# Decoder layer with self-attention, cross-attention and expert-choice mixture of experts

A Trainium2 kernel in raw Bass, and a series of changes to it. Each change is traced through the code, then its result is given.

The attention part runs 32 jobs (16 batches of self-attention, then 16 of cross-attention) as a software pipeline: slot n scores job n, transposes and mixes job n - 1, and projects job n - 2. Four slots form a step k, and each step but the last also prepares a later group of four batches: the vector engine computes `stats` and `first_guess`, Pool refines `rs` in `newton`, the vector engine runs `normalise` into `normed4`, and PE and Act turn it into `normed4_t`. PE writes PSUM, the vector engine and Act empty it, Pool builds `keys_bd` and `values`, and SP moves data. The tail computes router logits per group, picks 32 tokens per expert in each batch, gathers them, runs the experts and scatters the results. All order between engines comes from counting semaphores; `drain()` orders dependent instructions within the vector engine and Pool.

## The inputs

The reference program's inputs, by name, type and shape:

~~~text
x: float32 [16, 128, 128]
ctx_1024: float32 [16, 128, 128]
L0_attn_Wq: float32 [128, 128]
L0_attn_bq: float32 [128]
L0_attn_Wk: float32 [128, 128]
L0_attn_bk: float32 [128]
L0_attn_Wv: float32 [128, 128]
L0_attn_bv: float32 [128]
L0_attn_Wo: float32 [128, 128]
L0_attn_bo: float32 [128]
L0_xattn_Wq: float32 [128, 128]
L0_xattn_Wk: float32 [128, 128]
L0_xattn_Wv: float32 [128, 128]
L0_xattn_bv: float32 [128]
L0_xattn_Wo: float32 [128, 128]
L0_xattn_bo: float32 [128]
L0_ffn_router_w1: float32 [128, 128]
L0_ffn_router_w2: float32 [128, 16]
L0_ffn_w1: float32 [16, 128, 256]
L0_ffn_w2: float32 [16, 128, 256]
L0_ffn_w3: float32 [16, 256, 128]
~~~

## The kernel

This version passes the check below. Parts that the changes do not touch are left out, as marked.

~~~python
import numpy as np
import concourse.bass as bass
from concourse import mybir
from contextlib import ExitStack
B, S, D = 16, 128, 128
H, HD = 16, 8
E, CAP, F = 16, 32, 256
HT = 4
NG = B // HT
MT = F // 128
EPS = 1e-5
SCALE = HD ** -0.5
MASKED = -1e30
RSQRT_MAGIC = 1597463007
NEWTON = 3
LOW_BITS = 12
C_ID, C_IOTA = 0, 128
C_END = C_IOTA + CAP
WQ, WK, WV, WO, XQ, XK, XV, XO, RW1 = range(9)
BV, BO, XBV, XBO = range(4)
def constants():
    c = np.zeros((128, C_END), np.float32)
    c[:, C_ID:C_ID + 128] = np.eye(128)
    p = np.arange(128)
    c[:, C_IOTA:C_IOTA + CAP] = np.arange(1, CAP + 1)
    own = np.zeros((128, HT), np.float32)
    own[p, (p // HD) % HT] = 1.0
    q, k = p[:, None], p[None, :]
    causal = np.where(k <= q, 0.0, MASKED)
    strict = np.where((k < q) | ((q == 0) & (k == 0)), 0.0, MASKED)
    return np.concatenate([c, own], 1), np.stack([np.eye(128), causal, strict], 1).astype(np.float32)
def decoder_kernel(nc, x, ctx_t, consts, masks, weights, bias_cols, bias_rows, rw2, expert_w, scratch, out):
    f32, f32r, bf16, i32 = mybir.dt.float32, mybir.dt.float32r, mybir.dt.bfloat16, mybir.dt.int32
    ALU, ACT, AX = mybir.AluOpType, mybir.ActivationFunctionType, mybir.AxisListType
    ctx = ExitStack()
    with ctx:
        def sb(name, shape, dt=f32):
            return ctx.enter_context(nc.sbuf_tensor(name, shape, dt))
        def ps(name, shape):
            return ctx.enter_context(nc.psum_tensor(name, shape, f32))
        def sem(name):
            return ctx.enter_context(nc.semaphore(name))
# ... lines 43 to 50 left out
        k_stack = late[:, 0:4096].rearrange("p (r g b t) -> p r g b t", r=2, g=4, b=HT)
        work = sb("work", [128, 8192])
        cst = sb("cst", [128, C_END + HT])
        maskf = sb("maskf", [128, 3, 128])
        ident = cst[:, C_ID:C_ID + 128]
        iota = cst[:, C_IOTA:C_IOTA + CAP]
        own = cst[:, C_END:C_END + HT]
        ident_b = sb("ident_b", [128, 128], bf16)
        mask_b = [sb(f"mask_b{i}", [128, HT, 128], bf16) for i in range(2)]
        wt = sb("wt", [128, 9, 128])
        wo_own = [sb(f"wo_own{i}", [128, HT, 128]) for i in range(2)]
        bcol = sb("bcol", [128, 2])
        bq_scaled = sb("bq_scaled", [128, 1])
        brow = sb("brow", [128, 4, 128])
        table_in = sb("table_in", [128, 1])
        table_out = sb("table_out", [128, 6])
        rw2p = sb("rw2p", [128, 32])
        keys_bd = [sb(f"keys_bd{r}", [128, 4, HT, 128], f32r) for r in range(2)]
        values = [sb(f"values{r}", [128, 128]) for r in range(2)]
        probs = [work[:, 4096 + 1024 * u:5120 + 1024 * u].rearrange("p (h k) -> p h k", h=8) for u in (0, 1)]
        probs_t = [work[:, 6144 + 512 * i:6656 + 512 * i] for i in range(4)]
        neg_max = [sb(f"neg_max{u}", [128, 8]) for u in range(2)]
        sums = [sb(f"sums{r}", [128, H]) for r in range(2)]
        rec_small = sb("rec_small", [128, H])
        rec = [sb(f"rec{r}", [128, H, HD]) for r in range(2)]
        rec_t = [sb(f"rec_t{r}", [128, 128]) for r in range(2)]
        heads = [sb(f"heads{r}", [128, HT, 128]) for r in range(2)]
        bn6 = sb("bn6", [128, B, 6])
        mv = sb("mv", [128, B, 2])
        var = sb("var", [128, B])
        rs = sb("rs", [128, B])
# ... lines 82 to 91 left out
        def by_group(area, i):
            return area[:, 512 * i:512 * i + 512].rearrange("p (g t) -> p g t", g=NG)
# ... lines 94 to 140 left out
        s_v = sem("s_v")
        s_scored = sem("s_scored")
        s_maxed = sem("s_maxed")
        s_exped = sem("s_exped")
        s_rec = sem("s_rec")
        s_rec_turned = sem("s_rec_turned")
        s_rec_copied = sem("s_rec_copied")
        s_turned = sem("s_turned")
        s_turn_copied = sem("s_turn_copied")
        s_turn3_copied = sem("s_turn3_copied")
        s_mixed = sem("s_mixed")
        s_heads = sem("s_heads")
        s_projected = sem("s_projected")
        s_added = sem("s_added")
        s_norm = sem("s_norm")
        s_norm3 = sem("s_norm3")
        s_norm_t = sem("s_norm_t")
        s_norm_tc = sem("s_norm_tc")
        s_hid = sem("s_hid")
        s_hid_s = sem("s_hid_s")
        s_logits = sem("s_logits")
        s_lmax = sem("s_lmax")
        s_lexp = sem("s_lexp")
        s_place = sem("s_place")
        s_place_t = sem("s_place_t")
        s_place_c = sem("s_place_c")
        s_sel = sem("s_sel")
        s_selw = sem("s_selw")
        s_gathered = sem("s_gathered")
        s_gat_copied = sem("s_gat_copied")
        s_scat = sem("s_scat")
        s_scat_copied = sem("s_scat_copied")
        s_w = [sem(f"s_w{r}") for r in range(4)]
        s_gate = sem("s_gate")
        s_value = sem("s_value")
        s_silu = sem("s_silu")
        s_act = sem("s_act")
        s_y = sem("s_y")
        s_yc = sem("s_yc")
        s_yd = [sem(f"s_yd{r}") for r in range(2)]
        s_comb = sem("s_comb")
        s_fin = sem("s_fin")
        s_out = sem("s_out")
        COMBINE_BANKS = (6, 7, 0, 1, 2, 3, 4, 5)
        turn_bank = (None, banks[1], banks[2], banks[4])
        hidden_bank = (banks[3], banks[1], banks[2], banks[5])
        logit_bank = (banks[0], banks[0], banks[0], banks[6])
        STACKED = 16 * 4
        CONSTS = 16 * 6
        block = ctx.enter_context(nc.Block())
        JOBS = 2 * B
        PREPS = JOBS // HT
        def at_least(n, least):
            return not isinstance(n, int) or n >= least
        def steps(engine, step, slot):
            step(0)
            with engine.Fori(1, 3) as k:
                step(k, SELF)
            step(3)
            step(4)
            with engine.Fori(5, 7) as k:
                step(k, CROSS)
            step(7)
            slot(JOBS, 0, PREPS)
            slot(JOBS + 1, 1, PREPS)
        SELF, CROSS = 0, 1
        KEYS, QUERIES, VALUES, TURN = range(4)
        def kind_of(n, kind):
            return kind if not isinstance(n, int) else SELF if n < B else CROSS
        def has_next(k):
            return not isinstance(k, int) or k < PREPS - 1
        def next_kind(k, kind):
            return kind if not isinstance(k, int) else SELF if k + 1 < NG else CROSS
        def batches_of(q, kind):
            return (q if kind == SELF else q - NG) * HT
        def batches_ahead(k, kind):
            return (k + 2) % NG * HT if isinstance(k, int) else ((2 if kind == SELF else 6) - k) * (B - HT)
        def parity(k, kind):
            return k % 2 if isinstance(k, int) else k * -1 + (2 if kind == SELF else 6)
        def next_parity(k, kind):
            return (k + 1) % 2 if isinstance(k, int) else k - (1 if kind == SELF else 5)
        def newton(vector, engine, cols):
            v, y, w = var[:, cols], rs[:, cols], tmp[:, cols]
            for i in range(NEWTON):
                if i > 0:
                    engine.drain()
                vector.tensor_tensor(w, y, y, ALU.mult)
                engine.drain()
                vector.tensor_tensor(w, w, v, ALU.mult)
                engine.drain()
                vector.tensor_scalar(w, w, -0.5, 1.5, ALU.mult, ALU.add)
                engine.drain()
                last = vector.tensor_tensor(y, y, w, ALU.mult)
            return last
        @block.sync
        def _(sp):
            for g in range(NG):
                sp.dma_start(resid[:, HT * g:HT * g + HT, :],
                             x[HT * g:HT * g + HT].rearrange("b s d -> s b d")).then_inc(s_x[g], 16)
                if g == 0:
                    sp.dma_start(cst[:], consts).then_inc(s_const, 16)
                    sp.dma_start(wt[:], weights).then_inc(s_const, 16)
                    sp.dma_start(maskf[:], masks).then_inc(s_const, 16)
                    sp.dma_start(bcol[:], bias_cols).then_inc(s_const, 16)
                    sp.dma_start(brow[:], bias_rows).then_inc(s_const, 16)
            sp.wait_ge(s_pool_const, 1)
            sp.dma_start(rw2p[:, 0:E], rw2).then_inc(s_const, 16)
            sp.dma_start(ctx_all, ctx_t).then_inc(s_ctx, 16)
            def write_parts(q, i):
                sp.wait_ge(s_split, q * 2 + i + 1)
                sp.dma_start(scratch[i], (k_parts, q_parts)[i]).then_inc((s_k_written, s_q_written)[i], 16)
            def stack_keys(q, r):
                if at_least(q, 2):
                    sp.wait_ge(s_keys, q * 4 - 4)
                sp.wait_ge(s_k_written, q * 16 + 16)
                for s in range(4):
                    sp.dma_start(k_stack[32 * s:32 * s + 32, r].rearrange("p g b t -> p g (b t)"),
                                 scratch[KEYS, :, (0, 1, 0, 1)[s], :].rearrange("(g p) t -> p g t", g=4)).then_inc(s_k_stack, 16)
            def stack_queries(q):
                sp.wait_ge(s_q_written, q * 16 + 16)
                for b in range(HT):
                    if at_least(q, 1):
                        sp.wait_ge(s_scored, (q * 4 + b) * 2 - 6)
                    for s in range(4):
                        sp.dma_start(q_stack[b][32 * s:32 * s + 32],
                                     scratch[QUERIES, :, (0, 0, 1, 1)[s], 128 * b:128 * b + 128]
                                     .rearrange("(g p) t -> p g t", g=4)).then_inc(s_q_stack[b], 16)
            def stack(q, r):
                write_parts(q, KEYS)
                stack_keys(q, r)
                write_parts(q, QUERIES)
                stack_queries(q)
# ... lines 273 to 280 left out
            def load(e, e4):
                sp.dma_start(ws[e4][:], expert_w[e]).then_inc(s_w[e4], 16)
            def spread(m, e4):
                sp.wait_ge(s_yc, m * 4 + e4 + 1)
                for b4 in range(HT):
                    dst = exp_out_g[CAP * e4:CAP * e4 + CAP, :, b4, m, :]
                    sp.dma_start(dst, y_s[e4 % 2][CAP * b4:CAP * b4 + CAP, :, :]).then_inc(s_yd[e4 % 2], 16)
# ... lines 288 to 302 left out
        def _(pe):
            pe.wait_ge(s_const, CONSTS)
            def piece(q, i, kind, bank):
# ... lines 306 to 315 left out
                elif i == KEYS:
                    if kind == CROSS:
                        pe.wait_ge(s_ctx4, q - NG + 1)
                    else:
                        pe.wait_ge(s_n4c, q + 1)
                    nc.tensor.matmul(bank, wt[:, wk, :], source[:], start=True, stop=True).then_inc(s_kp, 1)
                else:
                    for b in range(HT):
# ... lines 324 to 329 left out
            def score(n, b, u, kind):
                if at_least(n, 1):
                    pe.wait_ge(s_exped, n * 2 + u - 1)
                elif u == 0:
                    pe.wait_ge(s_qk_out, 2)
# ... lines 335 to 343 left out
            def turn(n, g):
                if g % 2 == 0:
                    pe.wait_ge(s_exped, n * 2 + g // 2 + 1)
                if g >= 2:
                    pe.wait_ge(s_turn_copied, n * 3 + g - 1)
                elif at_least(n, 1):
                    pe.wait_ge((s_turn_copied, s_turn3_copied)[g], (n * 3, n)[g])
                for j in range(HT):
                    last = nc.tensor.transpose(turn_p[g % 2][:, j, :], probs[g // 2][:, HT * (g % 2) + j, :], ident)
                last.then_inc(s_turned, 1)
            def mix(n, r, g):
                if g == 0:
                    pe.wait_ge(s_v, n + 1)
                    if at_least(n, 1):
                        pe.wait_ge(s_added, n)
                if g < 3:
                    pe.wait_ge(s_turn_copied, n * 3 + g + 1)
                else:
                    pe.wait_ge(s_turn3_copied, n + 1)
                rows = slice(32 * g, 32 * g + 32)
                last = nc.tensor.matmul(heads_p[rows], values[r][:, rows], probs_t[g], start=True, stop=True)
                if g == 3:
                    last.then_inc(s_mixed, 1)
            def turn_rec(n, r, b, k):
                pe.wait_ge(s_rec, n + 1)
                if b == 0 and not (isinstance(k, int) and k == PREPS):
                    pe.wait_ge(s_n4c, k + 2)
                elif not has_next(k):
                    pe.wait_ge(s_rec_copied, n)
                elif b == VALUES + 1:
                    pe.wait_ge(s_v_out, k + 2)
                else:
                    pe.wait_ge(s_qk_out, k * 2 + 2 + b)
                nc.tensor.transpose(aux_p[:, 0, :], rec[r][:].rearrange("p h i -> p (h i)"), ident).then_inc(s_rec_turned, 1)
            def project(n, r, kind):
                pe.wait_ge(s_heads, n + 1)
                for j in range(HT):
                    last = nc.tensor.matmul(heads_p[:, 0, :], heads[r][:, j, :], wo_own[kind][:, j, :],
                                            start=(j == 0), stop=(j == HT - 1))
                last.then_inc(s_projected, 1)
            def slot(n, b, k, kind=None):
                r = b % 2
                has, has1, has2 = not isinstance(n, int) or n < JOBS, at_least(n, 1) and (not isinstance(n, int) or n <= JOBS), at_least(n, 2)
                if has:
                    score(n, b, 0, kind_of(n, kind))
                if has2:
                    project(n - 2, r, kind_of(n - 2 if isinstance(n, int) else n, kind))
                if has1:
                    turn(n - 1, 0)
                    turn(n - 1, 1)
                    turn_rec(n - 1, 1 - r, b, k)
                if has:
                    score(n, b, 1, kind_of(n, kind))
                if has1:
                    mix(n - 1, 1 - r, 0)
                    mix(n - 1, 1 - r, 1)
                    turn(n - 1, 2)
                    turn(n - 1, 3)
                if has_next(k) and has:
                    if has1:
                        pe.wait_ge(s_rec_copied, n)
                    piece(k + 2 if b == TURN else k + 1, b, next_kind(k, kind), aux_p[:])
                if has1:
                    mix(n - 1, 1 - r, 2)
                    mix(n - 1, 1 - r, 3)
            def step(k, kind=None):
                for b in range(HT):
                    slot(k * HT + b, b, k, kind)
            steps(pe, step, slot)
            def turn_tokens(g):
                pe.wait_ge(*((s_norm, g) if g < NG - 1 else (s_norm3, 1)))
                for b in range(HT):
                    last = nc.tensor.transpose(turn_bank[g][:, b, :], norm[:, HT * g + b, :], ident)
                last.then_inc(s_norm_t, 1)
            def hidden(g):
                if g > 0:
                    pe.wait_ge(s_norm_tc, g)
                nc.tensor.matmul(hidden_bank[g], wt[:, RW1, :], (norm_t[g] if g else normed4_t[:]), start=True, stop=True).then_inc(s_hid, 1)
            def logits(g):
                pe.wait_ge(s_hid_s, g + 1)
                for b in range(HT):
                    last = nc.tensor.matmul(logit_bank[g][32 * b:32 * b + 32, g, :], rw2p[:], hid[g][:, b, :],
                                            start=True, stop=True)
                last.then_inc(s_logits, 1)
            pe.wait_ge(s_exped, JOBS * 2)
            hidden(0)
            for g in range(1, NG - 1):
                turn_tokens(g)
            for g in range(1, NG - 1):
                hidden(g)
            for g in range(NG - 1):
                logits(g)
            turn_tokens(NG - 1)
            hidden(NG - 1)
            logits(NG - 1)
            for i in range(2):
                pe.wait_ge(s_place, i + 1)
                for g in range(NG):
                    last = nc.tensor.transpose(banks[1 + i][:, g, :], place[i][:, g, :], ident)
                last.then_inc(s_place_t, 1)
            def gather(b):
                pe.wait_ge(s_sel, b + 1)
                if b >= 2:
                    pe.wait_ge(s_gat_copied, b - 1)
                nc.tensor.matmul(banks[4 + b % 2], norm[:, b, :], sel[b % 3][:], start=True, stop=True).then_inc(s_gathered, 1)
            pe.wait_ge(s_norm, 3)
            gather(0)
            for b in range(B):
                if b < B - 1:
                    gather(b + 1)
                pe.wait_ge(s_selw, b + 1)
                if b >= 2:
                    pe.wait_ge(s_scat_copied, b - 1)
                for m in range(4):
                    last = nc.tensor.transpose(banks[6 + b % 2][:, m, :], selw[b % 2][:, 4 * m:4 * m + 4, :], ident)
                last.then_inc(s_scat, 1)
            def gate_value(e, e4):
                pe.wait_ge(s_w[e4], (e - e4) * 4 + 16)
                for m in range(MT):
                    if not (isinstance(e, int) and e == 0):
                        pe.wait_ge(s_act, e * MT + m - 1)
                    cols = slice(128 * m, 128 * m + 128)
                    nc.tensor.matmul(banks[m], w1s[e4][:, cols], exp_in[:, e], start=True, stop=True).then_inc(s_gate, 1)
                    nc.tensor.matmul(banks[2 + m], w2s[e4][:, cols], exp_in[:, e], start=True, stop=True).then_inc(s_value, 1)
            def outputs(e, e4):
                r = e4 % 2
                pe.wait_ge(s_act, e * MT + MT)
                if not (isinstance(e, int) and e < 2):
                    pe.wait_ge(s_yc, e - 1)
                for g in range(NG):
                    for m in range(MT):
                        last = nc.tensor.matmul(banks[4 + r][:, g, :], act_s[r][:, m, 128 * g:128 * g + 128],
                                                w3s[e4][:, m, :], start=(m == 0), stop=(m == MT - 1))
                last.then_inc(s_y, 1)
# ... lines 478 to 487 left out
            def combine(g, bank, ms):
                for b in range(HT):
                    for m in ms:
                        last = nc.tensor.matmul(banks[bank][:, b, :], scatter[:, HT * g + b, m, :], exp_out[:, HT * g + b, m, :],
                                                start=(m == ms[0]), stop=(m == ms[-1]))
                last.then_inc(s_comb, 1)
# ... lines 494 to 504 left out
        def _(act):
            def load_table(i, function):
                nc.scalar.activation(table_out[:, i:i + 1], table_in[:], function)
            act.wait_ge(s_pool_const, 1)
            load_table(0, ACT.Exp)
            act.wait_ge(s_const, CONSTS)
            def piece(q, i, kind, bank):
                if i == TURN:
                    act.wait_ge(s_n4t, q + 1)
                    if at_least(q, 1):
                        act.wait_ge(s_qp, q)
                        act.wait_ge(s_vp, q)
                    nc.scalar.copy(normed4_t[:], bank).then_inc(s_n4c, 1)
                elif i in (QUERIES, KEYS):
                    done, stacked = ((s_kp, [s_k_stack]), (s_qp, s_q_stack))[i]
# ... lines 520 to 535 left out
            def exps(n, r, u):
                act.wait_ge(s_maxed, n * 2 + u + 1)
                if at_least(n, 1):
                    act.wait_ge(s_turned, n * 4 + 2 * u - 2)
                if at_least(n, 2) and u == 0:
                    act.wait_ge(s_rec, n - 1)
                for h in range(8):
                    last = nc.scalar.activation(probs[u][:, h, :], score_p[:, 2 * u + h // HT, h % HT, :], ACT.Exp,
                                                bias=neg_max[u][:, h:h + 1], accum_out=sums[r][:, 8 * u + h:8 * u + h + 1])
                last.then_inc(s_exped, 1)
            def slot(n, b, k, kind=None):
                has = not isinstance(n, int) or n < JOBS
                has1 = at_least(n, 1) and (not isinstance(n, int) or n <= JOBS)
                if has:
                    exps(n, b % 2, 0)
                if at_least(n, 1) and (not isinstance(n, int) or n <= JOBS):
                    act.wait_ge(s_rec_turned, n)
                    if at_least(n, 3):
                        act.wait_ge(s_heads, n - 2)
                    nc.scalar.copy(rec_t[1 - b % 2][:], aux_p[:, 0, :]).then_inc(s_rec_copied, 1)
                if has1:
                    act.wait_ge(s_turned, n * 4)
                    nc.scalar.copy(probs_t[3], turn_p[1][:].rearrange("p a b -> p (a b)")).then_inc(s_turn3_copied, 1)
                if has:
                    exps(n, b % 2, 1)
                    if has_next(k) and b != VALUES:
                        piece(k + 2 if b == TURN else k + 1, b, next_kind(k, kind), aux_p[:])
            def step(k, kind=None):
                for b in range(HT):
                    slot(k * HT + b, b, k, kind)
            steps(act, step, slot)
            def copy_tokens(g):
                act.wait_ge(s_norm_t, g)
                nc.scalar.copy(norm_t[g], turn_bank[g]).then_inc(s_norm_tc, 1)
            def silu_hidden(g):
                act.wait_ge(s_hid, g + 1)
                nc.scalar.activation(hid[g], hidden_bank[g], ACT.Silu).then_inc(s_hid_s, 1)
            def exp_logits(g):
                act.wait_ge(s_lmax, 1 if g < NG - 1 else 2)
                nc.scalar.activation(probs_e[:, g, :], logit_bank[g][:, g, :], ACT.Exp, bias=lneg[:, g:g + 1],
                                     accum_out=zsum[:, g:g + 1]).then_inc(s_lexp, 1)
            load_table(1, ACT.Silu)
            for g in range(1, NG - 1):
                copy_tokens(g)
            for g in range(NG - 1):
                silu_hidden(g)
            load_table(2, ACT.Exp)
            for g in range(NG - 1):
                exp_logits(g)
            load_table(4, ACT.Silu)
            copy_tokens(NG - 1)
            silu_hidden(NG - 1)
            load_table(5, ACT.Exp)
            exp_logits(NG - 1)
            load_table(3, ACT.Silu)
            act.wait_ge(s_place_t, 2)
            nc.scalar.copy(place_t[1], banks[2]).then_inc(s_place_c, 1)
            with act.Fori(0, B // 2) as b2:
                for r in range(2):
                    act.wait_ge(s_gathered, b2 * 2 + r + 1)
                    nc.scalar.copy(exp_in[:, :, b2 * 2 + r, :],
                                   banks[4 + r].rearrange("p a b -> p (a b)").rearrange("p (e c) -> p e c", e=E)
                                   ).then_inc(s_gat_copied, 1)
            def silu(e):
                for m in range(MT):
                    act.wait_ge(s_gate, e * MT + m + 1)
                    if not (isinstance(e, int) and e == 0):
                        act.wait_ge(s_act, e * MT + m - 1)
                    nc.scalar.activation(gate_s[m][:], banks[m], ACT.Silu).then_inc(s_silu, 1)
            def copy_out(e, e4):
                act.wait_ge(s_y, e + 1)
                if not (isinstance(e, int) and e < 2):
                    act.wait_ge(s_yd[e4 % 2], (e - e4) * 8 * HT + 16 * HT * (e4 // 2))
                nc.scalar.copy(y_s[e4 % 2][:], banks[4 + e4 % 2]).then_inc(s_yc, 1)
            silu(0)
            for e4 in range(3):
                silu(e4 + 1)
                copy_out(e4, e4)
            with act.Fori(1, E // 4) as m4:
                for e4 in range(4):
                    silu(m4 * 4 + e4)
                    if e4 == 0:
                        act.wait_ge(s_y, m4 * 4)
                        act.wait_ge(s_yd[1], m4 * 32 * HT - 16 * HT)
                        nc.scalar.copy(y_s[1][:], banks[5]).then_inc(s_yc, 1)
                    else:
                        copy_out(m4 * 4 + e4 - 1, e4 - 1)
            copy_out(E - 1, 3)
        @block.gpsimd
        def _(pool):
            nc.gpsimd.memset(table_in[:], 0.0)
            nc.gpsimd.memset(rw2p[:], 0.0).then_inc(s_pool_const, 1)
            nc.gpsimd.memset(ones[:, :, 1:128], 1.0)
            nc.gpsimd.memset(ones[:, :, 0:1], 0.0).then_inc(s_pool_const, 1)
            def add_bias(q, kind):
                pool.wait_ge(s_n4, q + 1)
                group = resid[:, bass.ds(batches_of(q, kind), HT), :]
                row = brow[:, BO if kind == SELF else XBO, :].unsqueeze(1).broadcast_to([128, HT, 128])
                nc.gpsimd.tensor_tensor(group, group, row, ALU.add).then_inc(s_biased, 1)
            def fetch_keys(n, r, b, stacked, ring):
                pool.wait_ge(s_k_stack, stacked * STACKED)
                if at_least(n, 2):
                    pool.wait_ge(s_scored, n * 2 - 2)
                nc.gpsimd.tensor_tensor(keys_bd[r][:], k_stack[:, ring, :, b, :].unsqueeze(2).broadcast_to([128, 4, HT, 128]),
                                        own.unsqueeze(1).unsqueeze(3).broadcast_to([128, 4, HT, 128]), ALU.mult
                                        ).then_inc(s_keys, 1)
            def fetch_values(n, r, kind, k):
                pool.wait_ge(s_v_out, k + 1)
                if at_least(n, 2):
                    pool.wait_ge(s_mixed, n - 1)
                nc.gpsimd.tensor_copy(values[r][:], vt[:, n if kind == SELF else n - B, :]).then_inc(s_v, 1)
            pool.wait_ge(s_const, CONSTS)
            fetch_keys(0, 0, 0, 1, 0)
            add_bias(0, SELF)
            def step(k, kind=None):
                for b in range(HT):
                    n = k * HT + b
                    fetch_values(n, b % 2, kind_of(n, kind), k)
                    if b == 0 and has_next(k) and next_kind(k, kind) == CROSS:
                        group = ctx_all[:, bass.ds(k + 1 - NG, 1), :]
                        pool.wait_ge(s_ctx, 16)
                        nc.gpsimd.tensor_copy(ctx4[:].rearrange("p b t -> p (b t)").unsqueeze(1), group).then_inc(s_ctx4, 1)
                    if b < 3:
                        fetch_keys(n + 1, (b + 1) % 2, b + 1, k + 1, parity(k, kind))
                    elif has_next(k):
                        fetch_keys(n + 1, 0, 0, k + 2, next_parity(k, kind))
                    if b == 3 and not has_next(k):
                        pool.wait_ge(s_stats, k + 1)
                        newton(nc.gpsimd, pool, slice(0, 3 * HT)).then_inc(s_rs, 1)
                        pool.wait_ge(s_rs, PREPS)
                        for g in (1, 2, 0):
                            for i in range(HT * g, HT * g + HT):
                                last = nc.gpsimd.tensor_scalar(norm[:, i, :], resid[:, i, :], mv[:, i, 0:1], rs[:, i:i + 1],
                                                               ALU.subtract, ALU.mult)
                            last.then_inc(s_norm, 1)
                    if b == 1 and has_next(k):
                        pool.wait_ge(s_stats, k + 1)
                        newton(nc.gpsimd, pool, slice(0, HT)).then_inc(s_rs, 1)
                    if b == 3 and has_next(k):
                        add_bias(k + 1, next_kind(k, kind))
            def no_slot(n, b, k):
                pass
            steps(pool, step, no_slot)
            pool.wait_ge(s_place_c, 1)
            for b in range(B):
                pool.wait_ge(s_sel, b + 1)
                if b >= 2:
                    pool.wait_ge(s_scat, b - 1)
                weight = place_t[1][:, b // HT, 32 * (b % HT):32 * (b % HT) + E]
                nc.gpsimd.tensor_tensor(selw[b % 2][:], sel[b % 3][:], weight.unsqueeze(2).broadcast_to([128, E, CAP]),
                                        ALU.mult).then_inc(s_selw, 1)
        @block.vector
        def _(dve):
            def stats(first, col):
                for i in range(HT):
                    nc.vector.bn_stats(bn6[:, col + i, :], resid[:, first + i, :])
                dve.drain()
                for i in range(HT):
                    nc.vector.bn_aggr(mv[:, col + i, :], bn6[:, col + i, :])
            def first_guess(cols):
                v, i = var[:, cols], rsi[:, cols]
                dve.drain()
                nc.vector.tensor_scalar(v, mv[:, cols, 1], EPS, None, ALU.add)
                dve.drain()
                nc.vector.tensor_scalar(i, v.bitcast(i32), 1, None, ALU.logical_shift_right)
                dve.drain()
                return nc.vector.tensor_scalar(rs[:, cols].bitcast(i32), i, -1.0, float(RSQRT_MAGIC), ALU.mult, ALU.add)
            def rsqrt(cols):
                first_guess(cols)
                dve.drain()
                newton(nc.vector, dve, cols)
                dve.drain()
            def normalise(first, col, target=None, count=0):
                if not (isinstance(count, int) and count == 0):
                    dve.wait_ge(s_n4t, count)
                for b in range(HT):
                    last = nc.vector.tensor_scalar((normed4 if target is None else target)[:, b, :], resid[:, first + b, :], mv[:, bass.ds(col + b, 1), 0],
                                                   rs[:, bass.ds(col + b, 1)], ALU.subtract, ALU.mult)
                return last
            dve.wait_ge(s_x[0], 16)
            stats(0, 0)
            rsqrt(slice(0, HT))
            normalise(0, 0).then_inc(s_n4, 1)
            dve.wait_ge(s_const, CONSTS)
            nc.vector.tensor_copy(ident_b[:], maskf[:, 0, :])
            for i in range(2):
                nc.vector.tensor_copy(mask_b[i][:], maskf[:, 1 + i, :].unsqueeze(1).broadcast_to([128, HT, 128]))
            for i, w in enumerate((WO, XO)):
                last = nc.vector.tensor_tensor(wo_own[i][:], wt[:, w, :].unsqueeze(1).broadcast_to([128, HT, 128]),
                                               own.unsqueeze(2).broadcast_to([128, HT, 128]), ALU.mult)
            nc.vector.tensor_scalar(bq_scaled[:], bcol[:, 0:1], SCALE, None, ALU.mult).then_inc(s_dve_const, 1)
            def values_out(q, kind, bank):
                dve.wait_ge(s_vp, q + 1)
                row = brow[:, BV if kind == SELF else XBV, :].unsqueeze(1).broadcast_to([128, HT, 128])
                nc.vector.tensor_tensor(vt[:, bass.ds(batches_of(q, kind), HT), :], bank, row, ALU.add).then_inc(s_v_out, 1)
            def split(q, i):
                parts = (k_parts, q_parts)[i]
                dve.wait_ge(s_qk_out, q * 2 + i + 1)
                high, low = parts[:, 0, :], parts[:, 1, :]
                nc.vector.tensor_scalar(high.bitcast(i32), low.bitcast(i32), LOW_BITS, LOW_BITS,
                                        ALU.logical_shift_right, ALU.logical_shift_left)
                dve.drain()
                nc.vector.tensor_tensor(low, low, high, ALU.subtract).then_inc(s_split, 1)
            split(0, KEYS)
            split(0, QUERIES)
# ... lines 741 to 744 left out
            rsqrt(slice(0, HT))
            normalise(HT, 0, count=1).then_inc(s_n4, 1)
            def maximum(n, u):
                dve.wait_ge(s_scored, n * 2 + u + 1)
                nc.vector.tensor_reduce(neg_max[u][:], score_p[:, 2 * u:2 * u + 2].rearrange("p a h k -> p (a h) k"),
                                        AX.X, ALU.max, negate=True).then_inc(s_maxed, 1)
            def copy_turned(n, g):
                dve.wait_ge(s_turned, n * 4 + g + 1)
                nc.vector.tensor_copy(probs_t[g], turn_p[g % 2][:].rearrange("p a b -> p (a b)")).then_inc(s_turn_copied, 1)
            def slot(n, b, k, kind=None):
                r = b % 2
                has, has1, has2 = not isinstance(n, int) or n < JOBS, at_least(n, 1) and (not isinstance(n, int) or n <= JOBS), at_least(n, 2)
                ahead = has and has_next(k)
                if has:
                    maximum(n, 0)
                if has1:
                    dve.wait_ge(s_exped, n * 2)
                    nc.vector.reciprocal(rec_small[:], sums[1 - r][:])
                    dve.drain()
                    if at_least(n, 3):
                        dve.wait_ge(s_rec_turned, n - 2)
                    nc.vector.tensor_copy(rec[1 - r][:], rec_small[:].unsqueeze(2).broadcast_to([128, H, HD])).then_inc(s_rec, 1)
                if has2:
                    batch = n - 2 if kind_of(n - 2 if isinstance(n, int) else n, kind) == SELF else n - 2 - B
                    if b == 2:
                        dve.wait_ge(s_biased, k + 1)
                    dve.wait_ge(s_projected, n - 1)
                    nc.vector.tensor_tensor(resid[:, batch, :], heads_p[:, 0, :], resid[:, batch, :], ALU.add).then_inc(s_added, 1)
                if ahead and b in (QUERIES + 1, KEYS + 1):
                    split(k + 1, b - 1)
                if has1:
                    copy_turned(n - 1, 0)
                    copy_turned(n - 1, 1)
                if has:
                    maximum(n, 1)
                if has1:
                    copy_turned(n - 1, 2)
                if ahead and b == VALUES:
                    values_out(k + 1, next_kind(k, kind), aux_p[:])
                if has1:
                    dve.wait_ge(s_rec_copied, n)
                    dve.wait_ge(s_mixed, n)
                    nc.vector.tensor_tensor(heads[1 - r][:], heads_p[:], rec_t[1 - r][:].unsqueeze(1).broadcast_to([128, HT, 128]),
                                            ALU.mult).then_inc(s_heads, 1)
                if ahead and b == 0:
                    stats(batches_ahead(k, kind), 0)
                    first_guess(slice(0, HT)).then_inc(s_stats, 1)
                elif ahead and b == 2:
                    dve.wait_ge(s_rs, k + 1)
                    normalise(batches_ahead(k, kind), 0, count=k + 2).then_inc(s_n4, 1)
                elif has and not has_next(k) and b < 3:
                    stats(b * HT, b * HT)
                    if b == 2:
                        first_guess(slice(0, 3 * HT)).then_inc(s_stats, 1)
            def step(k, kind=None):
                for b in range(HT):
                    slot(k * HT + b, b, k, kind)
            steps(dve, step, slot)
            dve.wait_ge(s_added, JOBS)
            stats(B - HT, B - HT)
            rsqrt(slice(B - HT, B))
            normalise(B - HT, B - HT, norm[:, B - HT:B]).then_inc(s_norm3, 1)
            def largest(groups):
                dve.wait_ge(s_logits, groups[-1] + 1)
                nc.vector.tensor_reduce(lneg[:, groups[0]:groups[-1] + 1], logit_bank[groups[0]][:, groups[0]:groups[-1] + 1, :],
                                        AX.X, ALU.max, negate=True).then_inc(s_lmax, 1)
                for i in range(CAP // 8):
                    source = probs_e if i == 0 else left
                    for g in groups:
                        if i == 0:
                            dve.wait_ge(s_lexp, g + 1)
                        nc.vector.max(top[:, g, 8 * i:8 * i + 8], source[:, g, :])
                    dve.drain()
                    for g in groups:
                        nc.vector.match_replace(left[:, g, :], top[:, g, 8 * i:8 * i + 8], source[:, g, :], -1.0)
                    dve.drain()
            largest(range(NG - 1))
            largest(range(NG - 1, NG))
            nc.vector.tensor_scalar(picked, left, 0.0, None, ALU.is_lt)
            nc.vector.reduce_sum(tsum[:], top[:], AX.X)
# ... lines 825 to 829 left out
            dve.drain()
            nc.vector.tensor_tensor(place[0], left, picked, ALU.mult).then_inc(s_place, 1)
            nc.vector.reciprocal(tsum[:], tsum[:])
            dve.drain()
# ... lines 834 to 840 left out
            def select(b):
                if b >= 3:
                    dve.wait_ge(s_selw, b - 2)
                    dve.wait_ge(s_gathered, b - 2)
                slots = place_t[0][:, b // HT, 32 * (b % HT):32 * (b % HT) + E]
                nc.vector.tensor_tensor(sel[b % 3][:], slots.unsqueeze(2).broadcast_to([128, E, CAP]),
                                        iota.unsqueeze(1).broadcast_to([128, E, CAP]), ALU.is_equal).then_inc(s_sel, 1)
            select(0)
            select(1)
            for b in range(B):
                if b < B - 2:
                    select(b + 2)
                dve.wait_ge(s_scat, b + 1)
                nc.vector.tensor_copy(scatter[:, b, :, :], banks[6 + b % 2]).then_inc(s_scat_copied, 1)
            def activate(e, r):
                for m in range(MT):
                    dve.wait_ge(s_silu, e * MT + m + 1)
                    dve.wait_ge(s_value, e * MT + m + 1)
                    if not (isinstance(e, int) and e < 2):
                        dve.wait_ge(s_y, e - 1)
                    nc.vector.tensor_tensor(act_s[r][:, m, :], gate_s[m][:], banks[2 + m].rearrange("p a b -> p (a b)"),
                                            ALU.mult).then_inc(s_act, 1)
            activate(0, 0)
            activate(1, 1)
# ... lines 865 to 867 left out
            for i in range(2 * NG):
# ... lines 869 to 871 left out
                tokens = resid[:, HT * (i % NG):HT * (i % NG) + HT, :]
                nc.vector.tensor_tensor(tokens, banks[COMBINE_BANKS[i]], tokens, ALU.add).then_inc(s_fin, 1)
def kernel(x, ctx_1024, L0_attn_Wq, L0_attn_bq, L0_attn_Wk, L0_attn_bk, L0_attn_Wv, L0_attn_bv, L0_attn_Wo, L0_attn_bo,
           L0_xattn_Wq, L0_xattn_Wk, L0_xattn_Wv, L0_xattn_bv, L0_xattn_Wo, L0_xattn_bo,
# ... lines 876 to 897 left out
    aps = {k: nc.dram_tensor(k, v.shape, mybir.dt.from_np(v.dtype), kind="ExternalInput").ap() for k, v in arrays.items()}
    out = nc.dram_tensor("out", (B, S, D), mybir.dt.float32, kind="ExternalOutput").ap()
    scratch = nc.dram_tensor("scratch", (2, 128, 2, HT * S), mybir.dt.float32, kind="Internal").ap()
# ... lines 901 to 903 left out
~~~

## The check

Each version is built for the chip and then run in the instruction-level simulator with its race detector on. The run must end, and the outputs must be finite and agree with the reference within bounds. A version can fail by a data race (a PSUM bank conflict among them), a semaphore race, a deadlock, NaN or inf, wrong values, a read of memory that it has not written, or a refusal by the build. The simulator fills memory that was never written with NaN and refuses most reads of bytes that still belong to an earlier tile.

## Change 1, to the kernel above

~~~diff
--- before.py
+++ after.py
@@ -781,18 +781,19 @@
                     copy_turned(n - 1, 2)
                 if ahead and b == VALUES:
                     values_out(k + 1, next_kind(k, kind), aux_p[:])
+                if ahead and b == 0:
+                    stats(batches_ahead(k, kind), 0)
+                if ahead and b == 1:
+                    first_guess(slice(0, HT)).then_inc(s_stats, 1)
+                if ahead and b == 3:
+                    dve.wait_ge(s_rs, k + 1)
+                    normalise(batches_ahead(k, kind), 0, count=k + 2).then_inc(s_n4, 1)
                 if has1:
                     dve.wait_ge(s_rec_copied, n)
                     dve.wait_ge(s_mixed, n)
                     nc.vector.tensor_tensor(heads[1 - r][:], heads_p[:], rec_t[1 - r][:].unsqueeze(1).broadcast_to([128, HT, 128]),
                                             ALU.mult).then_inc(s_heads, 1)
-                if ahead and b == 0:
-                    stats(batches_ahead(k, kind), 0)
-                    first_guess(slice(0, HT)).then_inc(s_stats, 1)
-                elif ahead and b == 2:
-                    dve.wait_ge(s_rs, k + 1)
-                    normalise(batches_ahead(k, kind), 0, count=k + 2).then_inc(s_n4, 1)
-                elif has and not has_next(k) and b < 3:
+                if has and not has_next(k) and b < 3:
                     stats(b * HT, b * HT)
                     if b == 2:
                         first_guess(slice(0, 3 * HT)).then_inc(s_stats, 1)
~~~

The change moves `stats` and `normalise` ahead of the `heads` multiply and shifts `first_guess` to `b == 1` and `normalise` to `b == 3`. Two things are to be checked: whether `s_n4` rises before the vector engine waits on any `mix` that PE issues after the TURN `piece`, and whether Pool's `newton` at `b == 1` can raise `s_rs` without anything the vector engine issues after its wait.

In slot n = 4k + 3 PE issues the TURN `piece` ahead of `mix(n - 1, 1 - r, 3)`, which raises `s_mixed`. The vector engine runs `normalise`, lifting `s_n4` from k + 2 to k + 3, and only then meets `dve.wait_ge(s_mixed, n)`. Its `s_n4t` wait for k + 2 is old: `turn_rec` in slot 4k waits for `s_n4c` k + 2, which Act raises after `s_n4t` k + 2, and the vector engine left slot 4k on PE's later `s_mixed` 4k. For k = 0 the KEYS `piece` of slot 0 needs `s_n4c` 2 ahead of `s_mixed` 1. The Trainium skill's TensorE page has matmuls complete in program order.

Pool's `newton` at b == 1 follows waits for `s_mixed` 4k and `s_scored` 8k + 2, both awaited by the vector engine in slot 4k. `s_stats` k + 1 comes from `first_guess` in slot 4k + 1; `s_v_out` k + 1 and the stacked keys rest on vector work of step k - 1 or earlier. All of it precedes the `s_rs` wait in slot 4k + 3.

Verdict: it passes the check.

Result: the version passed the check.

## Change 2, on top of change 1

~~~diff
--- before.py
+++ after.py
@@ -668,7 +668,7 @@
                                 last = nc.gpsimd.tensor_scalar(norm[:, i, :], resid[:, i, :], mv[:, i, 0:1], rs[:, i:i + 1],
                                                                ALU.subtract, ALU.mult)
                             last.then_inc(s_norm, 1)
-                    if b == 1 and has_next(k):
+                    if b == 2 and has_next(k):
                         pool.wait_ge(s_stats, k + 1)
                         newton(nc.gpsimd, pool, slice(0, HT)).then_inc(s_rs, 1)
                     if b == 3 and has_next(k):
@@ -793,6 +793,9 @@
                     dve.wait_ge(s_mixed, n)
                     nc.vector.tensor_tensor(heads[1 - r][:], heads_p[:], rec_t[1 - r][:].unsqueeze(1).broadcast_to([128, HT, 128]),
                                             ALU.mult).then_inc(s_heads, 1)
+                if ahead and b == 0:
+                    stats(batches_ahead(k, kind), 0)
+                    first_guess(slice(0, HT)).then_inc(s_stats, 1)
                 if has and not has_next(k) and b < 3:
                     stats(b * HT, b * HT)
                     if b == 2:
~~~

The change moves Pool's `newton` to `b == 2` and adds a `stats` and `first_guess` block at `b == 0` after the `heads` multiply, keeping the earlier calls. Two things are to be checked: whether Pool can reach `newton` at `b == 2` before the vector engine's `s_rs` wait at `b == 3`, and whether `s_stats` at `k + 1` means that every write of `var` and `rs` for that step is finished.

Before `newton` in job 4k + 2 Pool waits for `s_mixed` 4k + 1, `s_scored` 8k + 4 and `s_stats` k + 1. The vector engine has awaited the first two and raised the third by the end of slot 4k + 1, so its `s_rs` wait in slot 4k + 3 can be met.

`s_stats` now gains two counts per step. It stands at 1 after slot 0, yet `first_guess` in slot 1 still rewrites `var` and `rs`, so count k + 1 is no completion and `newton` may overlap that rewrite.

A fault comes sooner, in slot 0. There `has1` is false, so the `reciprocal`, its drain and the `heads` multiply are skipped and the two `stats(batches_ahead(k, kind), 0)` calls are adjacent. The first ends in four `bn_aggr` reading `bn6`, behind its only drain; the second opens with `bn_stats` writing `bn6` column 0. No drain or semaphore orders that write after the read. Both calls store equal values from batches 8 to 11, so this overlap alone would not change a value, but the check counts it as a data race.

Verdict: it fails with a data race.

Result: the version failed with a data race.

~~~text
RaceCondition: Single-core race (core 0)
WRITE(bn6) without proper synchronization with prior op READ(bn6) which is DVE instruction #72, but this WRITE is only synchronized with DVE instructions through #71.
Prior Instruction I-4238 : DVE BNStatsAggregate out=[dt.float32@mv_set:[[32, 128], [1, 2]]] in=[dt.float32@bn6_set:[[96, 128], [1, 6]]] 
Current Instruction I-4242 : DVE BNStats out=[dt.float32@bn6_set:[[96, 128], [1, 6]]] in=[dt.float32@resid_set+1024:[[2048, 128], [1, 128]]] 
~~~

## Change 3, on top of change 1

~~~diff
--- before.py
+++ after.py
@@ -783,16 +783,15 @@
                     values_out(k + 1, next_kind(k, kind), aux_p[:])
                 if ahead and b == 0:
                     stats(batches_ahead(k, kind), 0)
-                if ahead and b == 1:
                     first_guess(slice(0, HT)).then_inc(s_stats, 1)
-                if ahead and b == 3:
-                    dve.wait_ge(s_rs, k + 1)
-                    normalise(batches_ahead(k, kind), 0, count=k + 2).then_inc(s_n4, 1)
                 if has1:
                     dve.wait_ge(s_rec_copied, n)
                     dve.wait_ge(s_mixed, n)
                     nc.vector.tensor_tensor(heads[1 - r][:], heads_p[:], rec_t[1 - r][:].unsqueeze(1).broadcast_to([128, HT, 128]),
                                             ALU.mult).then_inc(s_heads, 1)
+                if ahead and b == 2:
+                    dve.wait_ge(s_rs, k + 1)
+                    normalise(batches_ahead(k, kind), 0, count=k + 2).then_inc(s_n4, 1)
                 if has and not has_next(k) and b < 3:
                     stats(b * HT, b * HT)
                     if b == 2:
~~~

The change returns `first_guess` to `b == 0` and `normalise` to `b == 2` after the `heads` multiply, leaving `stats` and `first_guess` ahead of that multiply. Two things are to be checked: whether `var` and `rs` are free of readers and of Pool's `newton` when `first_guess` rewrites them, and whether `s_rs` and `s_n4t` can reach the counts `normalise` awaits at `b == 2` without later vector work.

Pool's `newton` of step k - 1 works on `var` and `rs` and ends by raising `s_rs` to k. The vector engine waited for that count in slot 4k - 2, so Pool is finished with both when `first_guess` runs in slot 4k. The other reader of `rs`, the `normalise` of slot 4k - 2, is on the vector engine itself, and `first_guess` opens with `dve.drain()`; at k = 0 the same drain follows `normalise(HT, 0, count=1)`. The next `newton` waits for `s_stats` k + 1, which rises once per step, on the last instruction of `first_guess`.

At b == 1 Pool needs `s_mixed` 4k, `s_scored` 8k + 2 and `s_stats` k + 1, all of slot 4k, so `s_rs` k + 1 needs nothing from slot 4k + 2 onward. For `s_n4t` k + 2, `turn_rec` in slot 4k waits for `s_n4c` k + 2, which Act raises after that count; at k = 0 the KEYS `piece` of slot 0 waits for `s_n4c` 2. `s_n4` rises one slot before the TURN `piece`, so no `mix` that the vector engine awaits ahead of `normalise` is issued behind that `piece`.

Verdict: it passes the check.

Result: the version passed the check.

## Change 4, on top of change 1

~~~diff
--- before.py
+++ after.py
@@ -668,7 +668,7 @@
                                 last = nc.gpsimd.tensor_scalar(norm[:, i, :], resid[:, i, :], mv[:, i, 0:1], rs[:, i:i + 1],
                                                                ALU.subtract, ALU.mult)
                             last.then_inc(s_norm, 1)
-                    if b == 1 and has_next(k):
+                    if b == 2 and has_next(k):
                         pool.wait_ge(s_stats, k + 1)
                         newton(nc.gpsimd, pool, slice(0, HT)).then_inc(s_rs, 1)
                     if b == 3 and has_next(k):
@@ -793,6 +793,9 @@
                     dve.wait_ge(s_mixed, n)
                     nc.vector.tensor_tensor(heads[1 - r][:], heads_p[:], rec_t[1 - r][:].unsqueeze(1).broadcast_to([128, HT, 128]),
                                             ALU.mult).then_inc(s_heads, 1)
+                if ahead and b == 3:
+                    dve.wait_ge(s_rs, k + 1)
+                    normalise(batches_ahead(k, kind), 0, count=k + 2).then_inc(s_n4, 1)
                 if has and not has_next(k) and b < 3:
                     stats(b * HT, b * HT)
                     if b == 2:
~~~

The change moves Pool's `newton` to `b == 2` and adds a `normalise` at `b == 3` after the `heads` multiply, keeping the one before it. Two things are to be checked: whether Pool can raise `s_rs` before the vector engine needs it at `b == 3`, and whether each count of `s_n4` stands for one group's `normed4`, left unwritten until PE has transposed it.

The waits that Pool's job 4k + 2 adds ahead of `newton` are `s_mixed` 4k + 1, `s_scored` 8k + 4 and `s_stats` k + 1. The vector engine has passed the first two and raised the third in slot 4k + 1, so `s_rs` k + 1 can rise before slot 4k + 3 asks for it.

`s_n4` is 2 before the loop and now gains two counts per step. Slot 3 lifts it to 4 with group 2 still in `normed4`; group 3 is written only in slot 7. In the version it starts from, slot 7 brings `s_n4` to 4, and the vector engine cannot leave that slot without `s_mixed` 7, which PE raises behind its TURN `piece`. So that `piece` can ask for no more than 4, a count that now stands since slot 3.

PE's last other link to the vector engine before the `piece` is `s_turn_copied` 20, from `copy_turned(6, 1)`. The vector engine issues `maximum(7, 1)`, `copy_turned(6, 2)` and then `normalise` after it. Nothing orders PE's read of `normed4` behind that write, so PE can transpose group 2's values or a mixture.

Verdict: it fails with a data race.

Result: the version failed with a data race.

~~~text
RaceCondition: Single-core race (core 0)
READ(normed4) without proper synchronization with prior op WRITE(normed4) which is DVE instruction #169, but this READ is only synchronized with DVE instructions through #166.
Prior Instruction I-4585 : DVE TensorScalarPtr wait:S[s_n4t]>=R[DVE_tmp_4527] out=[dt.float32@normed4_set:[[512, 128], [1, 128]]] in=[dt.float32@resid_set:R[DVE_tmp_4386][[2048, 128], [1, 128]], dt.float32@mv_set:[[32, 128], [2, 1]], dt.float32@rs_set:[[16, 128], [1, 1]]] op0=AluOpType.subtract reverse0=False op1=AluOpType.mult reverse1=False apply_transpose=False is_tensor_scalar_addr=False is_scalar_tensor_tensor=False is_tensor_tensor_scan=False negate_second_output=False 
[cut]
~~~

## Change 5, on top of change 1

~~~diff
--- before.py
+++ after.py
@@ -668,7 +668,7 @@
                                 last = nc.gpsimd.tensor_scalar(norm[:, i, :], resid[:, i, :], mv[:, i, 0:1], rs[:, i:i + 1],
                                                                ALU.subtract, ALU.mult)
                             last.then_inc(s_norm, 1)
-                    if b == 1 and has_next(k):
+                    if b == 2 and has_next(k):
                         pool.wait_ge(s_stats, k + 1)
                         newton(nc.gpsimd, pool, slice(0, HT)).then_inc(s_rs, 1)
                     if b == 3 and has_next(k):
@@ -777,6 +777,9 @@
                     copy_turned(n - 1, 1)
                 if has:
                     maximum(n, 1)
+                if ahead and b == 3:
+                    dve.wait_ge(s_rs, k + 1)
+                    normalise(batches_ahead(k, kind), 0, count=k + 2).then_inc(s_n4, 1)
                 if has1:
                     copy_turned(n - 1, 2)
                 if ahead and b == VALUES:
@@ -785,9 +788,6 @@
                     stats(batches_ahead(k, kind), 0)
                 if ahead and b == 1:
                     first_guess(slice(0, HT)).then_inc(s_stats, 1)
-                if ahead and b == 3:
-                    dve.wait_ge(s_rs, k + 1)
-                    normalise(batches_ahead(k, kind), 0, count=k + 2).then_inc(s_n4, 1)
                 if has1:
                     dve.wait_ge(s_rec_copied, n)
                     dve.wait_ge(s_mixed, n)
~~~

The change moves Pool's `newton` to `b == 2` and places `normalise` at `b == 3` between `maximum(n, 1)` and `copy_turned(n - 1, 2)`. Two things are to be checked: whether Pool's waits before `newton` can all be met without vector work issued after the `s_rs` wait, and whether `s_n4t` can reach `k + 2` without PE needing that `copy_turned(n - 1, 2)`.

In job 4k + 2 Pool waits for `s_v_out` k + 1, `s_mixed` 4k + 1 and `s_scored` 8k + 4, then for `s_stats` k + 1 in front of `newton`. `values_out` gave the first in step k - 1 or before the loop. The vector engine awaited the next two in slot 4k + 1, at `dve.wait_ge(s_mixed, n)` and in `maximum(n, 1)`, and raised `s_stats` there in `first_guess`. The stacked keys rest on `split(k, KEYS)`, also earlier. Nothing that this `newton` needs is issued after the `s_rs` wait of slot 4k + 3.

Count k + 2 of `s_n4t` belongs to group k + 1. `turn_rec` in slot 4k waits for `s_n4c` k + 2, which Act raises after `s_n4t` k + 2; at k = 0 the KEYS `piece` of slot 0 waits for `s_n4c` 2. PE's `s_mixed` then let the vector engine out of an earlier slot, so the count is met well ahead of slot 4k + 3. In this slot PE needs `copy_turned(n - 1, 2)` only for `mix(n - 1, 1 - r, 2)`, behind the TURN `piece`, while `turn(n - 1, 2)` and `turn(n - 1, 3)` need just the two earlier copies.

Verdict: it passes the check.

Result: the version passed the check.
